# A change to a kernel

A Trainium2 kernel in raw Bass. Each change is traced through the code before it is run; then its result is given, and at the end why.

## The inputs

From the reference program:

~~~python
kernel_name = 'mk_xattn_ffn_d2_seqx_r8_1f18a5'
~~~

The reference program's inputs, by name, type and shape:

~~~text
x: float32 [8, 128, 128]
ctx_768: float32 [8, 128, 96]
L0_xattn_Wq: float32 [128, 128]
L0_xattn_bq: float32 [128]
L0_xattn_Wkv: float32 [256, 96]
L0_xattn_bkv: float32 [256]
L0_xattn_Wo: float32 [128, 128]
L0_xattn_bo: float32 [128]
L0_ffn_router_w: float32 [8, 128]
L0_ffn_expert_fc: float32 [8, 128, 512]
L0_ffn_expert_proj: float32 [8, 128, 512]
L1_xattn_Wq: float32 [128, 128]
L1_xattn_bq: float32 [128]
L1_xattn_Wk: float32 [96, 128]
L1_xattn_bk: float32 [128]
L1_xattn_Wv: float32 [96, 128]
L1_xattn_bv: float32 [128]
L1_xattn_Wo: float32 [128, 128]
L1_xattn_bo: float32 [128]
L1_ffn_Wg: float32 [128, 8]
L1_ffn_bg: float32 [8]
L1_ffn_W1: float32 [8, 128, 256]
L1_ffn_b1: float32 [8, 256]
L1_ffn_W2: float32 [8, 256, 128]
L1_ffn_b2: float32 [8, 128]
~~~

## The kernel

This version passes the check below. Parts that the changes do not touch are left out, as marked.

~~~python
# ... lines 1 to 6 stand in the diff
E = 8
F0, F1 = 4 * D, 2 * D
N = B * L
P = 128
C0, C1 = F0 // P, F1 // P
TILES = (N + E * (P - 1)) // P
XS_PARTS = [(0, 2), (2, 8), (8, TILES)]
# ... lines 14 to 25 stand in the diff
        out[name] = (at, at + n)
        at += n
    return out, at
A_AT, A_N = columns(A_COLS)
R_AT, R_N = columns(R_COLS)
def build(nc, x_in, ctx_in, wa_in, wr_in, fc_in, proj_in, w1_in, w2_in, b2_in, out):
    fp32, bf16, i32 = mybir.dt.float32, mybir.dt.bfloat16, mybir.dt.int32
    ALU, ACT, AX = mybir.AluOpType, mybir.ActivationFunctionType, mybir.AxisListType.X
    AXY = mybir.AxisListType.XY
# ... lines 35 to 37 left out
    with ctx:
        def sb(name, shape, dt=fp32):
            return ctx.enter_context(nc.sbuf_tensor(name, shape, dt))
        def sem(name):
            return ctx.enter_context(nc.semaphore(name))
        ident = sb("ident", [P, P])
# ... lines 44 to 52 stand in the diff
        upto = sb("upto", [P, E, E])
        tile_no = sb("tile_no", [P, TILES])
        wa = sb("wa", [P, A_N])
        wr = sb("wr", [P, R_N])
        ctxT = sb("ctxT", [DC, B * M])
        fc = sb("fc", [P, E, F0])
# ... lines 59 to 62 left out
        def wcol(layer, name):
            if layer == 0 and name in A_AT:
                lo, hi = A_AT[name]
                return wa[:, lo:hi]
            lo, hi = R_AT[name + str(layer) if name in ("wo", "bo") else name]
            return wr[:, lo:hi]
# ... lines 69 to 85 stand in the diff
        OT = sb("OT", [P, B, L])
        stats = sb("stats", [P, B, 6])
# ... lines 88 to 90 left out
        qk_sums = sb("qk_sums", [P, 16])
        ctxsum = sb("ctxsum", [DC, B])
        vmean = sb("vmean", [P, B])
        tn2 = sb("tn2", [P, 16])
        nan_rows = sb("nan_rows", [P, 1])
        nan_any = sb("nan_any", [P, 1], i32)
# ... lines 97 to 123 left out
        gates = sb("gates", [P, B, E])
        gT = sb("gT", [E, B, L])
# ... lines 126 to 132 stand in the diff
        dve_const = sem("dve_const")
        dve_chain, act_chain, pool_chain = sem("dve_chain"), sem("act_chain"), sem("pool_chain")
# ... lines 135 to 146 stand in the diff
            sem(n) for n in ("scattered", "xsT_ps", "xsT_sb", "fc_rdy", "h_ps", "h_relu", "h_sq", "yt_ps", "yt_sb"))
        lg1_ps, lg1_sub, lg1_exp, gates_rdy, gT_ps, gT_sb, b2_ps, b2_added = (
            sem(n) for n in ("lg1_ps", "lg1_sub", "lg1_exp", "gates_rdy", "gT_ps", "gT_sb", "b2_ps", "b2_added"))
        up_ps, hT_rdy, dn_ps, x_exp = (sem(n) for n in ("up_ps", "hT_rdy", "dn_ps", "x_exp"))
        s_out = sem("s_out")
        xs_in = [sem(f"xs_in{i}") for i in range(len(XS_PARTS))]
# ... lines 153 to 161 stand in the diff
            sp.dma_start(ctxT[:], ctx_in).then_inc(s_ctx, 16)
            sp.dma_start(wa[:, 0:A_FIRST], wa_in[:, 0:A_FIRST]).then_inc(s_wa, 16)
            sp.dma_start(wa[:, A_FIRST:A_N], wa_in[:, A_FIRST:A_N]).then_inc(s_wq, 16)
            sp.dma_start(wr[:], wr_in).then_inc(s_wr, 16)
            sp.dma_start(proj[:], proj_in).then_inc(s_fc, 16)
            sp.dma_start(b2[:], b2_in).then_inc(s_b2, 16)
            sp.dma_start(w1[:, 0, :], w1_in[0]).then_inc(s_w12[0], 16)
            sp.dma_start(w2[:, 0], w2_in[0]).then_inc(s_w12[0], 16)
            sp.dma_start(w1[:, 1, :], w1_in[1]).then_inc(s_w12[1], 16)
            sp.dma_start(w2[:, 1], w2_in[1]).then_inc(s_w12[1], 16)
# ... lines 172 to 194 stand in the diff
                sp.dma_start(w2[:, e % 2], w2_in[e]).then_inc(s_w12[e % 2], 16)
            for half in range(2):
                sp.wait_ge(x_exp, 2 * (E - 1) + half + 1)
                sp.dma_start(out.rearrange("(b t) d -> t b d", t=L)[:, 4 * half:4 * half + 4, :],
                             xr[:, 4 * half:4 * half + 4, :]).then_inc(s_out, 16)
            sp.wait_ge(s_out, 32)
        @block.gpsimd
        def _(pool):
            count = [0]
            def link(ins):
                count[0] += 1
                ins.then_inc(pool_chain, 1)
                pool.wait_ge(pool_chain, count[0])
# ... lines 208 to 211 left out
            nc.gpsimd.memset(zeros[:], 0.0).then_inc(pool_const, 1)
# ... lines 213 to 222 left out
            def rsqrt(k, half):
                pool.wait_ge(ln_var, 2 * k + half + 1)
                sl = slice(4 * half, 4 * half + 4)
                nc.gpsimd.tensor_tensor(rstd[:, sl], ve[:, sl], minus_half[:, sl], ALU.pow).then_inc(ln_rstd, 1)
            def add_bo(layer, k):
                pool.wait_ge(s_wr, 16)
                for half in range(2):
                    pool.wait_ge(ln_norm, 2 * k + half + 1)
                    sl = slice(4 * half, 4 * half + 4)
                    nc.gpsimd.tensor_tensor(xr[:, sl, :], xr[:, sl, :],
                                            wcol(layer, "bo").unsqueeze(1).to_broadcast([P, 4, D]),
                                            ALU.add).then_inc(bo_added, 1)
# ... lines 235 to 247 left out
            for b in range(B):
                pool.indirect_dma_start(yg[:, b, :], None, slots_y,
                                        bass.IndirectOffsetOnAxis(slot_i[:, b:b + 1], 0)).then_inc(gathered[b], 16)
                if b == 5:
# ... lines 252 to 258 stand in the diff
            act.dma_start(xr[:], x_in.rearrange("(b t) d -> t b d", t=L)).then_inc(s_x, 16)
            count = [0]
            def link(ins):
                count[0] += 1
                ins.then_inc(act_chain, 1)
                act.wait_ge(act_chain, count[0])
            def ln_evac(k):
                for half in range(2):
                    act.wait_ge(ln_tr, 2 * k + half + 1)
                    if k == 1 and half == 0:
                        act.wait_ge(q_ps, 8)
                    if k == 2 and half == 0:
                        act.wait_ge(lg_ps, 1)
# ... lines 272 to 333 stand in the diff
                expert = act.value_load(eid[0:1, t:t + 1], min_val=0, max_val=E - 1)
                if t >= 2:
# ... lines 336 to 342 stand in the diff
            fc_copy(1)
            for t in range(TILES):
                act.wait_ge(h_ps, t + 1)
                if t >= 2:
                    act.wait_ge(h_sq, t - 1)
                nc.scalar.activation(hr[:, t % 2, :], ps[:, t % 2, :], ACT.Relu).then_inc(h_relu, 1)
# ... lines 349 to 355 stand in the diff
            nc.scalar.activation(pr[:], lg[:], ACT.Exp, scale=1.0 / TEMP).then_inc(lg1_exp, 1)
            def gates_evac():
                act.wait_ge(gT_ps, 1)
                nc.scalar.activation(gT[:].rearrange("p b l -> p (b l)"), ps[0:E, 6:8, :].rearrange("p a n -> p (a n)"),
                                     ACT.Copy).then_inc(gT_sb, 1)
            for e in range(E):
                act.wait_ge(s_w12[e % 2], 32 * (e // 2 + 1))
                for half in range(2):
                    for c in range(C1):
# ... lines 365 to 367 left out
                        nc.scalar.activation(hT[:, half, c, :], ps[:, 2 * half + c, :], ACT.Gelu,
                                             bias=w1[:, e % 2, F1 + c:F1 + c + 1]).then_inc(hT_rdy, 1)
# ... lines 370 to 372 left out
        def _(dve):
            count = [0]
            def link(ins):
                count[0] += 1
                ins.then_inc(dve_chain, 1)
                dve.wait_ge(dve_chain, count[0])
            def ln_stats(k, half):
                bs = range(4 * half, 4 * half + 4)
                sl = slice(4 * half, 4 * half + 4)
# ... lines 382 to 387 left out
                nc.vector.tensor_scalar(ve[:, sl], mv[:, sl, 1], LN_EPS, None, ALU.add).then_inc(ln_var, 1)
# ... lines 389 to 398 left out
            def v_evac(layer, bank):
                dve.wait_ge(v_ps, layer + 1)
                src = ps[:, bank:bank + 2, :].rearrange("p k (q g x) -> p (k q) g x", g=4, x=16)
                dst = vaug[:].rearrange("p b (c j g) x -> p (b c) j g x", c=2, j=2)
                for j in range(2):
# ... lines 404 to 425 stand in the diff
                    link(nc.vector.reciprocal(rc[:, b % 2, :].rearrange("p (q j) -> p q j", j=2), t[:, :, 16:18]))
                    if layer * B + b >= 2:
                        dve.wait_ge(a_ps, layer * B + b - 1)
                    nc.vector.tensor_tensor(
                        att[:, b % 2, :].rearrange("p (q j d) -> p q j d", j=2, d=DH),
                        t[:, :, 0:16].rearrange("p q (j d) -> p q j d", d=DH),
                        rc[:, b % 2, :].rearrange("p (q j) -> p q j", j=2).unsqueeze(3).to_broadcast([P, 8, 2, DH]),
                        ALU.mult).then_inc(att_sb, 1)
                def ot(b):
                    dve.wait_ge(a_ps, BB(layer, b))
                    ins = nc.vector.tensor_scalar(OT[:, b, :], ps[:, 7, 256:384], wcol(layer, "bv"), None, ALU.add)
                    if layer == 1:
                        link(ins)
                        ins = nc.vector.copy_predicated(OT[:, b, :], nan_any[:, 0:1].to_broadcast([P, L]),
                                                        vmean[:, b:b + 1].to_broadcast([P, L]))
                    ins.then_inc(ot_sb, 1)
                def add_and_stats(half):
# ... lines 443 to 465 stand in the diff
                ln_normalise(2 * layer + 1, 1)
            def guard():
                link(nc.vector.tensor_tensor(tn2[:], qk_sums[:], qk_sums[:], ALU.not_equal))
# ... lines 469 to 489 stand in the diff
                link(nc.vector.tensor_tensor(eq[:], eq[:], rank_down[:].unsqueeze(1).to_broadcast([P, B, E]), ALU.mult))
                link(nc.vector.tensor_reduce(lgm[:], eq[:], axis=AX, op=ALU.max))
                return nc.vector.tensor_tensor(onehot[:], eq[:], lgm[:].unsqueeze(2).to_broadcast([P, B, E]), ALU.is_equal)
            link(nc.vector.memset(vaug[:], 0.0))
            va = vaug[:].rearrange("p b (c j g) x -> p (b c) j g x", c=2, j=2)
# ... lines 495 to 526 stand in the diff
            first_max(lg, m1, oh).then_inc(oh_rdy, 1)
            dve.wait_ge(cum_ps, 1)
            link(nc.vector.tensor_scalar(tiles_i[:], ps[:, 7, 64:72], float(P - 1), None, ALU.add))
# ... lines 530 to 535 left out
            link(nc.vector.tensor_tensor(oh2[:], ps[:, 7, 0:64].rearrange("p (b e) -> p b e", e=E),
                                         base[:].unsqueeze(1).to_broadcast([P, B, E]), ALU.add))
            link(nc.vector.tensor_tensor(oh2[:], oh2[:], oh[:], ALU.mult))
            link(nc.vector.tensor_reduce(slot_f[:], oh2[:], axis=AX, op=ALU.add))
            nc.vector.tensor_copy(slot_i[:], slot_f[:]).then_inc(slot_rdy, 1)
            link(nc.vector.tensor_tensor(cmp[:], ends[:].unsqueeze(1).to_broadcast([P, TILES, E]),
# ... lines 542 to 548 stand in the diff
            def xsT_evac(t):
                dve.wait_ge(xsT_ps, t + 1)
# ... lines 551 to 553 left out
            def y_evac(t):
# ... lines 555 to 557 left out
                nc.vector.tensor_copy(ys[:, t % 2, :], ps[:, 3, 0:D]).then_inc(yt_sb, 1)
            xsT_evac(0)
            for t in range(TILES):
# ... lines 561 to 565 left out
                nc.vector.tensor_tensor(h2[:, t % 2, :], hr[:, t % 2, :], hr[:, t % 2, :], ALU.mult).then_inc(h_sq, 1)
# ... lines 567 to 569 left out
            for half in range(2):
                for b in range(4 * half, 4 * half + 4):
                    dve.wait_ge(gathered[b], 16)
                    ins = nc.vector.tensor_tensor(xr[:, b, :], xr[:, b, :], yg[:, b, :], ALU.add)
                link(ins)
# ... lines 575 to 581 stand in the diff
                                         wcol(1, "bg").unsqueeze(1).to_broadcast([P, B, E]), ALU.add))
            link(nc.vector.tensor_reduce(m1[:], lg[:], axis=AX, op=ALU.max))
            nc.vector.tensor_tensor(lg[:], lg[:], m1[:].unsqueeze(2).to_broadcast([P, B, E]), ALU.subtract).then_inc(lg1_sub, 1)
# ... lines 585 to 616 left out
        def _(pe):
            mm = nc.tensor.matmul
            def k_proj(layer, bank):
                for i in range(8):
                    half, k = i // 4, i % 4
                    if i >= 4:
                        pe.wait_ge(k_sb, 8 * layer + i - 3)
                    mm(ps[:, bank + k, :], wcol(layer, "wk")[0:DC, P * k:P * k + P],
                       ctxT[:, 512 * half:512 * half + 512], start=True, stop=True).then_inc(k_ps, 1)
# ... lines 626 to 630 left out
            def ln_transpose(k):
                for half in range(2):
                    pe.wait_ge(ln_norm, 2 * k + half + 1)
                    for i in range(4):
                        ins = nc.tensor.transpose(ps[:, 4 + half, 128 * i:128 * i + 128], xn[:, 4 * half + i, :], ident[:])
                    ins.then_inc(ln_tr, 1)
            def q_proj(layer):
                for i in range(8):
                    half, k = i // 4, i % 4
                    if k == 0:
                        pe.wait_ge(ln_xT, 4 * layer + half + 1)
                    if i >= 4:
                        pe.wait_ge(q_sb, 8 * layer + i - 3)
# ... lines 644 to 687 stand in the diff
                def a_transpose(b):
                    pe.wait_ge(att_sb, BB(layer, b))
# ... lines 690 to 729 stand in the diff
            pe.wait_ge(s_wa, 16)
            k_proj(0, 0)
            v_proj(0, 6)
            pe.wait_ge(pool_const, CONSTS)
            ln_transpose(0)
            pe.wait_ge(k_sb, 8)
# ... lines 736 to 742 stand in the diff
                if b % 4 == 0:
                    pe.wait_ge(ln_xT, 3 + b // 4)
                ins = mm(ps[:, 6, E * b:E * b + E], xT[:, L * b:L * b + L], wcol(0, "rw"), start=True, stop=True)
# ... lines 746 to 756 left out
            pe.wait_ge(k_sb, 16)
            v_proj(1, 6)
            def xs_transpose(t):
# ... lines 760 to 764 left out
                nc.tensor.transpose(ps[:, 2, 0:P], xs[:, t, :], ident[:]).then_inc(xsT_ps, 1)
# ... lines 766 to 792 left out
            down(TILES - 1)
# ... lines 794 to 801 stand in the diff
                if b % 4 == 0:
                    pe.wait_ge(ln_xT, 7 + b // 4)
                ins = mm(ps[:, 6, E * b:E * b + E], xT[:, L * b:L * b + L], wcol(1, "wg"), start=True, stop=True)
# ... lines 805 to 845 left out
def kernel(**inputs):
    import numpy as np
    import concourse.bacc as bacc
    from concourse.bass_utils import run_bass_kernel_spmd
    def get(name):
        return np.asarray(inputs[name])
    def rows(a):
# ... lines 853 to 880 stand in the diff
        ctxT=get("ctx_768").reshape(B * M, DC).T,
        wa=np.concatenate([layer0[n] for n in A_COLS], axis=1),
        wr=np.concatenate([rest[n] for n in R_COLS], axis=1),
        fc=get("L0_ffn_expert_fc").transpose(1, 0, 2),
# ... lines 885 to 897 left out
~~~

## The check

Each version is built for the chip and then run in the instruction-level simulator with its race detector on. The run must end, and the outputs must be finite and agree with the reference within bounds. A version can fail by a data race, a semaphore race, a deadlock, NaN or inf, wrong values, a read of memory that it has not written, or a refusal by the build. The simulator fills memory that was never written with NaN and refuses most reads of bytes that still belong to an earlier tile. The race detector takes semaphore waits and drains, with what follows from them, as order. Queue order serves between TensorE's matmuls and transposes, except in the row-tile case below; on another engine it does not order a compute instruction's write after an earlier compute instruction's read, whatever the distance. It also counts as data races, when nothing orders them, two engines on one PSUM bank and 32-partition quadrant, reads included; two matmuls from different row tiles of one tiling mode into one bank and quadrant; and two Pool instructions in which different Q7 cores both read or both write the same 16 partitions, the cores being counted from each operand's start partition. A wait on an engine's compute instruction covers its earlier compute instructions. Most reads of SBUF or PSUM bytes last written under another tensor's name are refused, padding included.

## Change 1, to the kernel above

~~~diff
--- before.py
+++ after.py
@@ -1,6 +1,7 @@
 import concourse.bass as bass
 from concourse import mybir
 from contextlib import ExitStack
+import math
 B, L, D = 8, 128, 128
 M, DC = 128, 96
 H, DH = 16, 8
@@ -14,12 +15,19 @@
 SCALE = float(DH) ** -0.5
 CLAMP = 10000.0 / SCALE
 TEMP = 5.0
+LAG = 5
+VLAG = LAG + 1
+STEPS = 2 * B + LAG + 3
+PTR = 8
+TRR = 4
+FLOOR = 2.0 ** -96
+FLOOR_SHIFT = -CLAMP + 96 * math.log(2.0) / SCALE
 GATE_EPS = 1e-9
 LN_EPS = 1e-5
-A_COLS = dict(wk=512, wv=128, bk=4, bkl=4, bv=1, bq=4, bql=4, wq=512)
-R_COLS = dict(wo0=128, bo0=128, rw=8, wk=512, wv=128, wq=512, bq=4, bql=4, bk=4, bkl=4, bv=1, wo1=128, bo1=128,
+A_COLS = dict(wk=512, wv=128, bk=4, bv=1, bq=4, wq=512)
+R_COLS = dict(wo0=128, bo0=128, rw=8, wk=512, wv=128, wq=512, bq=4, bk=4, bv=1, wo1=128, bo1=128,
               wg=8, bg=8)
-A_FIRST = 512 + 128 + 4 + 4 + 1
+A_FIRST = 512 + 128 + 4 + 1
 def columns(sizes):
     at, out = 0, {}
     for name, n in sizes.items():
@@ -44,9 +52,8 @@
         ones_bf = sb("ones_bf", [P, P], bf16)
         ones = sb("ones", [P, P])
         before = sb("before", [P, P], bf16)
-        head_rows = sb("head_rows", [P, 4])
-        lo_q = sb("lo_q", [P, 1])
-        lo_k = sb("lo_k", [P, 1])
+        shift_row = sb("shift_row", [P, 1])
+        bk4 = sb("bk4", [P, 2, 4])
         zeros = sb("zeros", [P, D])
         minus_half = sb("minus_half", [P, B])
         rank_down = sb("rank_down", [P, E])
@@ -69,17 +76,14 @@
         xr = sb("xr", [P, B, D])
         xn = sb("xn", [P, B, D])
         xT = sb("xT", [P, N])
-        f32r = mybir.dt.float32r
-        qk4 = sb("qk4", [P, 4, N], f32r)
-        k4 = [fc[:].rearrange("p e f -> p (e f)").rearrange("p (k n) -> p k n", k=4).bitcast(f32r), qk4]
-        split = sb("split", [P, 2, 512], f32r)
-        kmask = sb("kmask", [P, 4, B, 4, M], f32r)
+        q4 = sb("q4", [P, 4, N])
+        k4 = sb("k4", [P, 4, N])
         vaug = sb("vaug", [P, B, H, 32])
         work = sb("work", [P, 4096])
         work2 = sb("work2", [P, 2048])
-        S_sb = work[:].rearrange("p (b u n) -> p b u n", b=2, u=2)
         mx = sb("mx", [P, B, H])
-        PT = work2[:].rearrange("p (k n) -> p k n", k=4)
+        mT = sb("mT", [H, TRR, L])
+        PT = sb("PT", [P, PTR, 512])
         osb = sb("osb", [P, 2, 256])
         rc = sb("rc", [P, 2, H])
         att = sb("att", [P, 2, D])
@@ -126,7 +130,6 @@
         hT = work2[:].rearrange("p (h c n) -> p h c n", h=2, c=C1)
         ps = ctx.enter_context(nc.psum_tensor("ps", [P, 8, 512], fp32))
         s_x, s_ctx, s_wa, s_wq, s_wr = sem("s_x"), sem("s_ctx"), sem("s_wa"), sem("s_wq"), sem("s_wr")
-        qk_hi = sem("qk_hi")
         s_fc, s_b2, s_zero = sem("s_fc"), sem("s_b2"), sem("s_zero")
         s_w12 = [sem("s_w12_0"), sem("s_w12_1")]
         pool_const = sem("pool_const")
@@ -135,12 +138,13 @@
         ln_var, ln_rstd, ln_norm, ln_tr, ln_xT = (sem(n) for n in ("ln_var", "ln_rstd", "ln_norm", "ln_tr", "ln_xT"))
         bo_added = sem("bo_added")
         k_ps, k_sb, v_ps, v_sb, q_ps, q_sb = (sem(n) for n in ("k_ps", "k_sb", "v_ps", "v_sb", "q_ps", "q_sb"))
-        kmask_dve, kmask_act, kmask_dma = sem("kmask_dve"), sem("kmask_act"), sem("kmask_dma")
-        guard_in, guard_cnt, guard_tot = (
-            sem(n) for n in ("guard_in", "guard_cnt", "guard_tot"))
-        s_ps, s_sub, p_rdy, pt_ps, pt_sb, o_ps, o_sb, t_ps, att_sb, a_ps, ot_sb, y_ps, x_attn = (
-            sem(n) for n in ("s_ps", "s_sub", "p_rdy", "pt_ps", "pt_sb", "o_ps", "o_sb", "t_ps", "att_sb",
-                             "a_ps", "ot_sb", "y_ps", "x_attn"))
+        guard_in, guard_cnt, guard_tot, guard_done = (
+            sem(n) for n in ("guard_in", "guard_cnt", "guard_tot", "guard_done"))
+        s_ps, s_top, top_clip, m_ps, m_sb = (sem(n) for n in ("s_ps", "s_top", "top_clip", "m_ps", "m_sb"))
+        t_row = [sem(f"t_row{i}") for i in range(TRR)]
+        st_ps, p_exp, p_clamp = sem("st_ps"), sem("p_exp"), sem("p_clamp")
+        o_ps, o_sb, t_ps, att_sb, a_ps, ot_sb, y_ps = (
+            sem(n) for n in ("o_ps", "o_sb", "t_ps", "att_sb", "a_ps", "ot_sb", "y_ps"))
         lg_ps, oh_rdy, cum_ps, slot_rdy, eid_rdy = (
             sem(n) for n in ("lg_ps", "oh_rdy", "cum_ps", "slot_rdy", "eid_rdy"))
         scattered, xsT_ps, xsT_sb, fc_rdy, h_ps, h_relu, h_sq, yt_ps, yt_sb = (
@@ -153,9 +157,9 @@
         y_out = [sem(f"y_out{i}") for i in range(2)]
         gathered = [sem(f"gathered{b}") for b in range(B)]
         CONSTS = 6
-        BU = lambda l, b, u: (l * B + b) * 2 + u + 1
-        BK = lambda l, b, k: (l * B + b) * 4 + k + 1
+        SB = lambda l, j: 4 * B * l + j + 1
         BB = lambda l, b: l * B + b + 1
+        y_bank = lambda half: (4 * B + half) % 3
         block = ctx.enter_context(nc.Block())
         @block.sync
         def _(sp):
@@ -172,23 +176,21 @@
             sp.wait_ge(pool_const, CONSTS)
             sp.dma_start(slots_x.rearrange("(t p) d -> p t d", p=P),
                          zeros[:].unsqueeze(1).to_broadcast([P, TILES, D])).then_inc(s_zero, 16)
-            sp.wait_ge(kmask_dve, 2)
-            sp.wait_ge(kmask_act, 2)
             sp.dma_start(fc[:], fc_in).then_inc(s_fc, 16)
+            def shift_rows(layer):
+                for b in range(B):
+                    sp.wait_ge(m_sb, BB(layer, b))
+                    for k in range(4):
+                        sp.dma_start(q4[DH:P:32, k, L * b:L * b + L],
+                                     mT[4 * k:4 * k + 4, b % TRR, :]).then_inc(t_row[b % TRR], 16)
+            shift_rows(0)
             sp.wait_ge(scattered, 16 * B)
             for i, (lo, hi) in enumerate(XS_PARTS):
                 sp.dma_start(xs[:, lo:hi, :], slots_x.rearrange("(t p) d -> p t d", p=P)[:, lo:hi, :]).then_inc(xs_in[i], 16)
-            sp.wait_ge(k_sb, 16)
-            sp.wait_ge(s_ps, BU(0, B - 1, 1))
-            def keys_in(i):
-                sp.dma_start(kmask[DH * i:DH * (i + 1), :, :, i % 4, :].rearrange("p k b m -> p (k b) m").bitcast(fp32),
-                             k4[1][DH * i:DH * (i + 1), :, :].rearrange("p k (b m) -> p (k b) m", m=M).bitcast(fp32))\
-                    .then_inc(kmask_dma, 16)
-            keys_in(H - 1)
             for t in range(TILES):
-                keys_in(t)
                 sp.wait_ge(yt_sb, t + 1)
                 sp.dma_start(slots_y[t * P:(t + 1) * P, :], ys[:, t % 2, :]).then_inc(y_out[t % 2], 16)
+            shift_rows(1)
             for e in range(2, E):
                 sp.wait_ge(dn_ps, 2 * (e - 1))
                 sp.dma_start(w1[:, e % 2, :], w1_in[e]).then_inc(s_w12[e % 2], 16)
@@ -252,7 +254,11 @@
                     rsqrt(2, 0)
             rsqrt(2, 1)
             add_bo(1, 2)
-            rsqrt(3, 0)
+            for j in range(4 * B):
+                if j == 4 * B - 4:
+                    rsqrt(3, 0)
+                pool.wait_ge(p_exp, SB(1, j))
+                nc.gpsimd.tensor_scalar(PT[:, j % PTR, :], PT[:, j % PTR, :], 1.0, FLOOR, ALU.min, ALU.max).then_inc(p_clamp, 1)
             rsqrt(3, 1)
         @block.scalar
         def _(act):
@@ -272,62 +278,49 @@
                     if k == 3 and half == 0:
                         act.wait_ge(q_ps, 16)
                     nc.scalar.activation(xT[:, 512 * half:512 * half + 512], ps[:, 4 + half, :], ACT.Copy).then_inc(ln_xT, 1)
-            def hi_parts(layer, is_k, bank):
-                produced = k_ps if is_k else q_ps
-                mask, bias = (lo_k, wcol(layer, "bkl")) if is_k else (lo_q, wcol(layer, "bql"))
+            def heads_evac(layer, is_k, bank):
+                made, done = (k_ps, k_sb) if is_k else (q_ps, q_sb)
+                bias = bk4[:, layer, :] if is_k else wcol(layer, "bq")
+                dst = k4 if is_k else q4
                 for i in range(8):
-                    act.wait_ge(produced, 8 * layer + i + 1)
-                    n = 16 * layer + (0 if is_k else 8) + i
-                    if n >= 2:
-                        of_q, before_layer, at = (n - 2) // 8 % 2, (n - 2) // 16, (n - 2) % 8
-                        act.wait_ge(q_sb if of_q else k_sb, 8 * before_layer + at + 1)
-                    nc.scalar.activation(split[:, n % 2, :], ps[:, bank + i % 4, :], ACT.Identity,
-                                         scale=mask[:, 0:1], bias=bias[:, i % 4:i % 4 + 1],
-                                         accum_out=qk_sums[:, n % 16:n % 16 + 1]).then_inc(qk_hi, 1)
+                    act.wait_ge(made, 8 * layer + i + 1)
+                    half, k = i // 4, i % 4
+                    at = i if is_k else 8 + i
+                    nc.scalar.activation(dst[:, k, 512 * half:512 * half + 512], ps[:, bank + k, :], ACT.Identity,
+                                         bias=bias[:, k:k + 1],
+                                         accum_out=qk_sums[:, at:at + 1] if layer else None).then_inc(done, 1)
             def attention(layer):
-                def exp(b, u):
-                    act.wait_ge(s_sub, BU(layer, b, u))
-                    z = S_sb[:, b % 2, u, :]
-                    if layer == 0:
-                        nc.scalar.activation(z, z, ACT.Exp, scale=SCALE).then_inc(p_rdy, 1)
-                    else:
-                        link(nc.scalar.activation(z, z, ACT.Relu, scale=-1.0))
-                        nc.scalar.activation(z, z, ACT.Exp, scale=-SCALE).then_inc(p_rdy, 1)
-                def pt_evac(b, k):
-                    act.wait_ge(pt_ps, BK(layer, b, k))
-                    if layer + b > 0:
-                        act.wait_ge(o_ps, 4 * (layer * B + b - 1) + k + 1)
-                    nc.scalar.activation(PT[:, k, :], ps[:, 4 + k % 2, :], ACT.Copy).then_inc(pt_sb, 1)
+                def exp(j):
+                    act.wait_ge(st_ps, SB(layer, j))
+                    if SB(layer, j) > PTR:
+                        act.wait_ge(o_ps, SB(layer, j) - PTR)
+                    nc.scalar.activation(PT[:, j % PTR, :], ps[:, 3 + j % 3, :], ACT.Exp, scale=SCALE).then_inc(p_exp, 1)
+                def top_evac(b):
+                    act.wait_ge(m_ps, BB(layer, b))
+                    if BB(layer, b) > TRR:
+                        act.wait_ge(t_row[b % TRR], 64 * ((BB(layer, b) - 1) // TRR))
+                    nc.scalar.activation(mT[:, b % TRR, :], ps[0:H, 7, 384:512], ACT.Copy).then_inc(m_sb, 1)
                 def o_evac(b):
-                    act.wait_ge(o_ps, 4 * (layer * B + b) + 4)
+                    act.wait_ge(o_ps, SB(layer, 4 * b + 3))
                     if layer * B + b >= 2:
                         act.wait_ge(t_ps, layer * B + b - 1)
                     nc.scalar.activation(osb[:, b % 2, :], ps[:, 6, 0:256], ACT.Copy).then_inc(o_sb, 1)
-                exp(0, 0)
-                exp(0, 1)
-                for b in range(B):
-                    for u in range(2):
-                        pt_evac(b, 2 * u)
-                        pt_evac(b, 2 * u + 1)
-                        if b + 1 < B:
-                            exp(b + 1, u)
-                    o_evac(b)
+                for n in range(STEPS):
+                    m = n - LAG
+                    if 0 <= m < 2 * B:
+                        exp(2 * m)
+                    if n % 2 == 0 and 2 <= n <= 2 * B:
+                        top_evac(n // 2 - 1)
+                    if 0 <= m < 2 * B:
+                        exp(2 * m + 1)
+                    b, last = divmod(n - VLAG, 2)
+                    if last and 0 <= b < B:
+                        o_evac(b)
             act.wait_ge(s_wa, 16)
             act.wait_ge(dve_const, 1)
-            hi_parts(0, True, 0)
+            heads_evac(0, True, 0)
             ln_evac(0)
-            for half in range(2):
-                act.wait_ge(k_sb, 4 * half + 4)
-                for k in range(4):
-                    for g in range(2, 4):
-                        ins = nc.scalar.activation(kmask[:, k, 4 * half:4 * half + 4, g, :],
-                                                   k4[0][:, k, 512 * half:512 * half + 512].bitcast(fp32)
-                                                   .rearrange("p (b m) -> p b m", m=M),
-                                                   ACT.Copy, scale=head_rows[:, g:g + 1])
-                ins.then_inc(kmask_act, 1)
-                if half == 0:
-                    act.wait_ge(s_wq, 16)
-                    hi_parts(0, False, 0)
+            heads_evac(0, False, 0)
             attention(0)
             ln_evac(1)
             def fc_copy(t):
@@ -336,7 +329,7 @@
                     act.wait_ge(h_ps, t - 1)
                 nc.scalar.activation(fcb[:, t % 2, :], fc[:, bass.ds(expert, 1), :].rearrange("p a f -> p (a f)"),
                                      ACT.Copy).then_inc(fc_rdy, 1)
-            hi_parts(1, True, 4)
+            heads_evac(1, True, 4)
             act.wait_ge(eid_rdy, 1)
             act.wait_ge(s_fc, 32)
             fc_copy(0)
@@ -349,7 +342,7 @@
                 if t + 2 < TILES:
                     fc_copy(t + 2)
             ln_evac(2)
-            hi_parts(1, False, 0)
+            heads_evac(1, False, 0)
             attention(1)
             ln_evac(3)
             act.wait_ge(lg1_sub, 1)
@@ -404,22 +397,15 @@
                     ins = nc.vector.tensor_copy(dst[:, :, j, :, 8 * j:8 * j + 8], src[:, :, :, 8 * j:8 * j + 8])
                 ins.then_inc(v_sb, 1)
             def attention(layer):
-                def scores(b, u):
-                    dve.wait_ge(s_ps, BU(layer, b, u))
-                    s = ps[:, 2 * u:2 * u + 2, :].rearrange("p k (h m) -> p (k h) m", m=M)
-                    top = mx[:, b, 8 * u:8 * u + 8]
-                    link(nc.vector.tensor_reduce(top, s, axis=AX, op=ALU.max))
-                    if layer == 1:
-                        link(nc.vector.tensor_scalar(top, top, -CLAMP, CLAMP, ALU.max, ALU.min))
-                    if b >= 2:
-                        dve.wait_ge(pt_ps, BK(layer, b - 2, 2 * u + 1))
-                    z = S_sb[:, b % 2, u, :].rearrange("p (h m) -> p h m", m=M)
-                    topb = top.unsqueeze(2).to_broadcast([P, 8, M])
-                    if layer == 0:
-                        ins = nc.vector.tensor_tensor(z, s, topb, ALU.subtract)
-                    else:
-                        ins = nc.vector.scalar_tensor_tensor(z, s, -CLAMP, topb, ALU.max, ALU.subtract)
-                    ins.then_inc(s_sub, 1)
+                def tops(j):
+                    dve.wait_ge(s_ps, SB(layer, j))
+                    b, g = divmod(j, 4)
+                    nc.vector.tensor_reduce(mx[:, b, g:H:4], ps[:, j % 3, :].rearrange("p (k m) -> p k m", m=M),
+                                            axis=AX, op=ALU.max).then_inc(s_top, 1)
+                def clip_tops(b):
+                    dve.wait_ge(s_top, SB(layer, 4 * b + 3))
+                    link(nc.vector.tensor_scalar(mx[:, b, :], mx[:, b, :], -CLAMP, CLAMP, ALU.max, ALU.min))
+                    nc.vector.tensor_scalar(mx[:, b, :], mx[:, b, :], FLOOR_SHIFT, None, ALU.max).then_inc(top_clip, 1)
                 def norm(b):
                     dve.wait_ge(t_ps, BB(layer, b))
                     t = ps[:, 7, 0:256].rearrange("p (q x) -> p q x", x=32)
@@ -443,23 +429,23 @@
                     dve.wait_ge(y_ps, 2 * layer + half + 1)
                     dve.wait_ge(bo_added, 2 * layer + half + 1)
                     sl = slice(4 * half, 4 * half + 4)
-                    link(nc.vector.tensor_tensor(xr[:, sl, :], ps[:, half, :].rearrange("p (b d) -> p b d", b=4),
+                    link(nc.vector.tensor_tensor(xr[:, sl, :], ps[:, y_bank(half), :].rearrange("p (b d) -> p b d", b=4),
                                                  xr[:, sl, :], ALU.add))
                     ln_stats(2 * layer + 1, half)
-                scores(0, 0)
-                scores(0, 1)
-                if layer == 1:
-                    guard()
-                for b in range(B + 1):
-                    if b + 1 < B:
-                        scores(b + 1, 0)
-                    if b > 0:
-                        norm(b - 1)
-                    if b + 1 < B:
-                        scores(b + 1, 1)
-                    if b > 0:
-                        ot(b - 1)
-                    if b == B - 1:
+                for n in range(STEPS):
+                    if n < 2 * B:
+                        tops(2 * n)
+                        tops(2 * n + 1)
+                    if layer == 1 and n == 0:
+                        guard()
+                    b, odd = divmod(n, 2)
+                    if layer == 1 and odd and b < B:
+                        clip_tops(b)
+                    if not odd and VLAG + 2 <= n <= VLAG + 2 * B:
+                        norm((n - VLAG - 2) // 2)
+                    if odd and VLAG + 3 <= n <= VLAG + 1 + 2 * B:
+                        ot((n - VLAG - 3) // 2)
+                    if n == VLAG + 11:
                         add_and_stats(0)
                 ln_normalise(2 * layer + 1, 0)
                 add_and_stats(1)
@@ -469,21 +455,8 @@
                 nc.vector.tensor_reduce(nan_rows[:], tn2[:], axis=AX, op=ALU.add).then_inc(guard_cnt, 1)
                 dve.wait_ge(guard_tot, 1)
                 nc.vector.tensor_scalar(vmean[:], ps[:, 7, B:2 * B], 1.0 / M, wcol(1, "bv"), ALU.mult, ALU.add)
-                link(nc.vector.tensor_scalar(nan_any[:], ps[:, 7, 16:17], 0.5, None, ALU.is_gt))
-            def parts(layer, is_k, bank):
-                bias = wcol(layer, "bk" if is_k else "bq")
-                dst = k4[layer] if is_k else qk4
-                for i in range(8):
-                    n = 16 * layer + (0 if is_k else 8) + i
-                    dve.wait_ge(qk_hi, n + 1)
-                    if n == 24:
-                        dve.wait_ge(kmask_dma, 16 * H)
-                    if n == 16:
-                        dve.wait_ge(s_ps, BU(0, B - 1, 1))
-                    half, k = i // 4, i % 4
-                    nc.vector.scalar_tensor_tensor(dst[:, k, 512 * half:512 * half + 512], ps[:, bank + k, :],
-                                                   bias[:, k:k + 1], split[:, n % 2, :].bitcast(fp32),
-                                                   ALU.add, ALU.subtract).then_inc(k_sb if is_k else q_sb, 1)
+                nc.vector.tensor_scalar(nan_any[:], ps[:, 7, 16:17], 0.5, None, ALU.is_gt).then_inc(guard_done, 1)
+                dve.wait_ge(guard_done, 1)
             def first_max(src, top, onehot):
                 link(nc.vector.tensor_reduce(top[:], src[:], axis=AX, op=ALU.max))
                 link(nc.vector.tensor_tensor(eq[:], src[:], top[:].unsqueeze(2).to_broadcast([P, B, E]), ALU.is_equal))
@@ -495,32 +468,18 @@
             for j in range(2):
                 nc.vector.memset(va[:, :, j, :, 16 + j:17 + j], 1.0)
             dve.wait_ge(pool_const, 1)
-            nc.vector.tensor_reduce(head_rows[:], ident[:].rearrange("p (t g d) -> p g t d", t=4, g=4), axis=AXY,
-                                    op=ALU.add)
-            nc.vector.tensor_reduce(lo_q[:], ident[:, 64:128], axis=AX, op=ALU.add)
-            nc.vector.tensor_reduce(lo_k[:], ident[:].rearrange("p (a t r) -> p t a r", a=2, t=2)[:, 1], axis=AXY,
-                                    op=ALU.add).then_inc(dve_const, 1)
-            dve.wait_ge(dve_const, 1)
+            link(nc.vector.tensor_reduce(shift_row[:], ident[:, DH:P:32], axis=AX, op=ALU.add))
+            dve.wait_ge(s_wa, 16)
+            nc.vector.tensor_scalar(bk4[:, 0, :], wcol(0, "bk"), shift_row[:, 0:1], None, ALU.subtract).then_inc(dve_const, 1)
             dve.wait_ge(s_x, 16)
             ln_stats(0, 0)
             ln_stats(0, 1)
             dve.wait_ge(s_wa, 16)
-            parts(0, True, 0)
             ln_normalise(0, 0)
             ln_normalise(0, 1)
-            for half in range(2):
-                for k in range(4):
-                    for g in range(2):
-                        ins = nc.vector.tensor_scalar(kmask[:, k, 4 * half:4 * half + 4, g, :],
-                                                      k4[0][:, k, 512 * half:512 * half + 512].bitcast(fp32)
-                                                      .rearrange("p (b m) -> p b m", m=M),
-                                                      head_rows[:, g:g + 1], None, ALU.mult)
-                ins.then_inc(kmask_dve, 1)
-                if half == 0:
-                    v_evac(0, 6)
-                    dve.wait_ge(s_wq, 16)
-                    parts(0, False, 0)
-            dve.wait_ge(s_wa, 16)
+            dve.wait_ge(s_wr, 16)
+            nc.vector.tensor_scalar(bk4[:, 1, :], wcol(1, "bk"), shift_row[:, 0:1], None, ALU.subtract).then_inc(dve_const, 1)
+            v_evac(0, 6)
             attention(0)
             dve.wait_ge(lg_ps, 1)
             link(nc.vector.tensor_copy(lg[:], ps[:, 6, 0:64].rearrange("p (b e) -> p b e", e=E)))
@@ -542,7 +501,6 @@
                                          tile_no[:].unsqueeze(2).to_broadcast([P, TILES, E]), ALU.is_le))
             link(nc.vector.tensor_reduce(eid_f[:], cmp[:], axis=AX, op=ALU.add))
             nc.vector.tensor_scalar(eid[:], eid_f[:], float(E - 1), None, ALU.min).then_inc(eid_rdy, 1)
-            parts(1, True, 4)
             v_evac(1, 6)
             nc.vector.tensor_reduce(ctxsum[:], ctxT[:].rearrange("p (b m) -> p b m", m=M), axis=AX,
                                     op=ALU.add).then_inc(guard_in, 1)
@@ -575,7 +533,6 @@
                 ln_stats(2, half)
             ln_normalise(2, 0)
             ln_normalise(2, 1)
-            parts(1, False, 0)
             attention(1)
             dve.wait_ge(lg1_ps, 1)
             link(nc.vector.tensor_tensor(lg[:], ps[:, 6, 0:64].rearrange("p (b e) -> p b e", e=E),
@@ -644,44 +601,61 @@
                     mm(ps[:, k, :], wcol(layer, "wq")[:, P * k:P * k + P], xT[:, 512 * half:512 * half + 512],
                        start=True, stop=True).then_inc(q_ps, 1)
             def attention(layer):
-                def scores(b, u):
-                    if b % 4 == 0 and u == 0:
-                        pe.wait_ge(q_sb, 8 * layer + 4 * (b // 4) + 4)
-                        if layer == 0:
-                            pe.wait_ge(kmask_dve, b // 4 + 1)
-                            pe.wait_ge(kmask_act, b // 4 + 1)
-                    if b > 0:
-                        pe.wait_ge(s_sub, BU(layer, b - 1, u))
-                    for i in range(2):
-                        k = 2 * u + i
-                        ins = mm(ps[:, k, :], qk4[:, k, L * b:L * b + L],
-                                 kmask[:, k, b, :, :].rearrange("p g m -> p (g m)"), start=True, stop=True)
-                    ins.then_inc(s_ps, 1)
-                def p_transpose(b, k):
-                    pe.wait_ge(p_rdy, BU(layer, b, k // 2))
-                    if b > 0 or k >= 2:
-                        pe.wait_ge(pt_sb, BK(layer, b, k) - 2)
-                    for g in range(4):
-                        at = 512 * (k % 2) + 128 * g
-                        ins = nc.tensor.transpose(ps[:, 4 + k % 2, 128 * g:128 * g + 128],
-                                                  S_sb[:, b % 2, k // 2, at:at + 128], ident[:])
-                    ins.then_inc(pt_ps, 1)
-                def values(b, k):
-                    pe.wait_ge(pt_sb, BK(layer, b, k))
-                    if b == 0 and k == 0:
-                        pe.wait_ge(v_sb, layer + 1)
-                    if b > 0 and k == 0:
-                        pe.wait_ge(o_sb, layer * B + b)
-                    c, j = k // 2, k % 2
-                    for g in range(4):
-                        ins = mm(ps[32 * g:32 * g + 32, 6, 128 * c:128 * c + 128], vaug[:, b, 4 * k + g, :],
-                                 PT[:, k, 128 * g:128 * g + 128], start=(j == 0), stop=(j == 1),
-                                 tile_position=(0, 32 * g))
+                def scores(n):
+                    b, u = divmod(n, 2)
+                    if u == 0 and b % 4 == 0:
+                        pe.wait_ge(q_sb, 8 * layer + b + 4)
+                    if n >= 2:
+                        pe.wait_ge(s_top, SB(layer, 2 * n - 2))
+                def scores_t(m):
+                    b, u = divmod(m, 2)
+                    if u == 0:
+                        pe.wait_ge(t_row[b % TRR], 64 * ((BB(layer, b) - 1) // TRR + 1))
+                    if m >= 2:
+                        pe.wait_ge(p_exp, SB(layer, 2 * m - 2))
+                def score(n, i, k):
+                    b, u = divmod(n, 2)
+                    r = 32 * (2 * u + i)
+                    ins = mm(ps[:, (2 * n + i) % 3, P * k:P * k + P], q4[r:r + DH, k, L * b:L * b + L],
+                             k4[r:r + DH, k, M * b:M * b + M], start=True, stop=True, tile_position=(r, 0))
+                    if k == 3:
+                        ins.then_inc(s_ps, 1)
+                def score_t(m, i, k):
+                    b, u = divmod(m, 2)
+                    r = 32 * (2 * u + i)
+                    ins = mm(ps[:, 3 + (2 * m + i) % 3, P * k:P * k + P], k4[r:r + DH + 1, k, M * b:M * b + M],
+                             q4[r:r + DH + 1, k, L * b:L * b + L], start=True, stop=True, tile_position=(r, 0))
+                    if k == 3:
+                        ins.then_inc(st_ps, 1)
+                def top_transpose(b):
+                    if layer == 0:
+                        pe.wait_ge(s_top, SB(layer, 4 * b + 3))
+                    else:
+                        pe.wait_ge(top_clip, b + 1)
+                    at = b - 4
+                    if at >= 0:
+                        pe.wait_ge(ot_sb, BB(layer, at))
+                    nc.tensor.transpose(ps[0:H, 7, 384:512], mx[:, b, :], ident[:]).then_inc(m_ps, 1)
+                def values(j):
+                    b, g = divmod(j, 4)
+                    c, first = g // 2, g % 2 == 0
+                    pe.wait_ge(p_exp if layer == 0 else p_clamp, SB(0, j))
+                    if g == 0:
+                        if b == 0:
+                            pe.wait_ge(v_sb, layer + 1)
+                        else:
+                            pe.wait_ge(o_sb, BB(layer, b - 1))
+                    for k in range(4):
+                        ins = mm(ps[32 * k:32 * k + 32, 6, 128 * c:128 * c + 128], vaug[:, b, 4 * g + k, :],
+                                 PT[:, j % PTR, 128 * k:128 * k + 128], start=first, stop=not first,
+                                 tile_position=(0, 32 * k))
                     ins.then_inc(o_ps, 1)
                 def o_transpose(b):
                     pe.wait_ge(o_sb, BB(layer, b))
-                    if layer * B + b > 0:
-                        pe.wait_ge(ot_sb, layer * B + b)
+                    if b + 4 <= B:
+                        pe.wait_ge(m_sb, BB(layer, b + 3))
+                    if b > 0:
+                        pe.wait_ge(ot_sb, BB(layer, b - 1))
                     for c in range(2):
                         ins = nc.tensor.transpose(ps[:, 7, 128 * c:128 * c + 128], osb[:, b % 2, 128 * c:128 * c + 128], ident[:])
                     ins.then_inc(t_ps, 1)
@@ -690,40 +664,43 @@
                     nc.tensor.transpose(ps[:, 7, 256:384], att[:, b % 2, :], ident[:]).then_inc(a_ps, 1)
                 def out_proj(half):
                     pe.wait_ge(s_wr, 16)
-                    pe.wait_ge(s_sub, BU(layer, B - 1, 0))
+                    pe.wait_ge(s_top, SB(layer, 4 * B - 3 + half))
                     pe.wait_ge(ot_sb, BB(layer, 4 * half + 3))
                     for i in range(4):
-                        ins = mm(ps[:, half, 128 * i:128 * i + 128], OT[:, 4 * half + i, :], wcol(layer, "wo"),
+                        ins = mm(ps[:, y_bank(half), 128 * i:128 * i + 128], OT[:, 4 * half + i, :], wcol(layer, "wo"),
                                  start=True, stop=True)
                     ins.then_inc(y_ps, 1)
-                scores(0, 0)
-                scores(0, 1)
-                if layer == 1:
-                    pe.wait_ge(guard_in, 1)
-                    mm(ps[:, 7, B:2 * B], wcol(1, "wv")[0:DC, :], ctxsum[:], start=True, stop=True)
-                    pe.wait_ge(guard_cnt, 1)
-                    mm(ps[:, 7, 16:17], ones[:], nan_rows[:], start=True, stop=True).then_inc(guard_tot, 1)
-                for b in range(B + 1):
-                    if b + 1 < B:
-                        scores(b + 1, 0)
-                    if b < B:
-                        p_transpose(b, 0)
-                        p_transpose(b, 1)
-                        values(b, 0)
-                    if b + 1 < B:
-                        scores(b + 1, 1)
-                    if b > 0:
-                        o_transpose(b - 1)
-                    if b < B:
-                        p_transpose(b, 2)
-                        values(b, 1)
-                        p_transpose(b, 3)
-                        values(b, 2)
-                    if b > 0:
-                        a_transpose(b - 1)
-                    if b < B:
-                        values(b, 3)
-                    if b == B - 1:
+                for n in range(STEPS):
+                    m = n - LAG
+                    if n < 2 * B:
+                        scores(n)
+                    if 0 <= m < 2 * B:
+                        scores_t(m)
+                    for k in range(4):
+                        for i in range(2):
+                            if n < 2 * B:
+                                score(n, i, k)
+                        for i in range(2):
+                            if 0 <= m < 2 * B:
+                                score_t(m, i, k)
+                    if layer == 1 and n == 0:
+                        pe.wait_ge(guard_in, 1)
+                        mm(ps[:, 7, B:2 * B], wcol(1, "wv")[0:DC, :], ctxsum[:], start=True, stop=True)
+                        pe.wait_ge(guard_cnt, 1)
+                        mm(ps[:, 7, 16:17], ones[:], nan_rows[:], start=True, stop=True).then_inc(guard_tot, 1)
+                    odd = n % 2
+                    if odd and VLAG + 3 <= n <= VLAG + 1 + 2 * B:
+                        a_transpose((n - VLAG - 3) // 2)
+                    if not odd and 2 <= n <= 2 * B:
+                        if layer == 1 and n == 2:
+                            pe.wait_ge(guard_done, 1)
+                        top_transpose(n // 2 - 1)
+                    if 0 <= n - VLAG < 2 * B:
+                        values(2 * (n - VLAG))
+                        values(2 * (n - VLAG) + 1)
+                    if not odd and VLAG + 2 <= n <= VLAG + 2 * B:
+                        o_transpose((n - VLAG - 2) // 2)
+                    if n == VLAG + 10:
                         out_proj(0)
                 out_proj(1)
             pe.wait_ge(s_ctx, 16)
@@ -736,7 +713,6 @@
             pe.wait_ge(s_wq, 16)
             q_proj(0)
             pe.wait_ge(v_sb, 1)
-            pe.wait_ge(q_sb, 8)
             attention(0)
             ln_transpose(1)
             for b in range(B):
@@ -794,8 +770,6 @@
             pe.wait_ge(v_sb, 2)
             ln_transpose(2)
             q_proj(1)
-            pe.wait_ge(kmask_dma, 16 * H)
-            pe.wait_ge(q_sb, 16)
             attention(1)
             ln_transpose(3)
             for b in range(B):
@@ -853,28 +827,28 @@
         out = np.zeros((P, a.shape[1]), a.dtype)
         out[:a.shape[0]] = a
         return out
-    def quads(a):
-        a = a.reshape(a.shape[0], 4, 1, 32)
-        return np.broadcast_to(a, (a.shape[0], 4, 4, 32)).reshape(a.shape[0], 512)
-    def bias4(a, rows_of=(0, 1, 2, 3)):
+    def spaced(a):
+        out = np.zeros((a.shape[0], 4, 4, 32), a.dtype)
+        out[..., 0:DH] = a.reshape(a.shape[0], 4, 4, DH)
+        return out.reshape(a.shape[0], 512)
+    def bias4(a):
         out = np.zeros((4, 32, 4), a.dtype)
-        for t in rows_of:
-            out[t] = a.reshape(4, 32).T
+        out[:, 0:DH, :] = a.reshape(4, 4, DH).transpose(1, 2, 0)
         return out.reshape(P, 4)
     def spread(a):
         return np.broadcast_to(a[None, :], (P, a.shape[0]))
-    vperm = np.array([DH * (8 * c + 4 * j + g) + d for c in range(2) for g in range(4) for j in range(2) for d in range(DH)])
+    vperm = np.array([DH * (4 * k + 2 * c + j) + d for c in range(2) for k in range(4) for j in range(2) for d in range(DH)])
     kv = get("L0_xattn_Wkv").reshape(H, 2, DH, DC)
     bkv = get("L0_xattn_bkv").reshape(H, 2, DH)
     layer0 = dict(
-        wk=quads(rows(kv[:, 0].reshape(D, DC).T)), wv=rows(kv[:, 1].reshape(D, DC)[vperm].T),
-        wq=quads(get("L0_xattn_Wq").T), bq=bias4(get("L0_xattn_bq")), bql=bias4(get("L0_xattn_bq"), (2, 3)),
-        bk=bias4(bkv[:, 0].reshape(D)), bkl=bias4(bkv[:, 0].reshape(D), (1, 3)), bv=bkv[:, 1].reshape(D)[vperm][:, None])
+        wk=spaced(rows(kv[:, 0].reshape(D, DC).T)), wv=rows(kv[:, 1].reshape(D, DC)[vperm].T),
+        wq=spaced(get("L0_xattn_Wq").T), bq=bias4(get("L0_xattn_bq")),
+        bk=bias4(bkv[:, 0].reshape(D)), bv=bkv[:, 1].reshape(D)[vperm][:, None])
     rest = dict(
         wo0=get("L0_xattn_Wo").T[vperm], bo0=spread(get("L0_xattn_bo")), rw=get("L0_ffn_router_w").T,
-        wk=quads(rows(get("L1_xattn_Wk"))), wv=rows(get("L1_xattn_Wv")[:, vperm]), wq=quads(get("L1_xattn_Wq")),
-        bq=bias4(get("L1_xattn_bq")), bql=bias4(get("L1_xattn_bq"), (2, 3)),
-        bk=bias4(get("L1_xattn_bk")), bkl=bias4(get("L1_xattn_bk"), (1, 3)), bv=get("L1_xattn_bv")[vperm][:, None],
+        wk=spaced(rows(get("L1_xattn_Wk"))), wv=rows(get("L1_xattn_Wv")[:, vperm]), wq=spaced(get("L1_xattn_Wq")),
+        bq=bias4(get("L1_xattn_bq")),
+        bk=bias4(get("L1_xattn_bk")), bv=get("L1_xattn_bv")[vperm][:, None],
         wo1=get("L1_xattn_Wo")[vperm], bo1=spread(get("L1_xattn_bo")), wg=get("L1_ffn_Wg"), bg=spread(get("L1_ffn_bg")))
     arrays = dict(
         x=get("x").reshape(N, D),
~~~

### Trace

1. The hunks, in order.
 - Constants: LAG=5, VLAG=6, STEPS=24, PTR=8, TRR=4, FLOOR. Column tables lose `bkl`, `bql`; A_FIRST is 645.
 - SBUF: `shift_row`, `bk4`, `q4`, `k4`, `mT`, `PT` are new; `qk4`, `split`, `kmask`, `S_sb` and the masks go.
 - Semaphores: `qk_hi`, `kmask_*`, `s_sub`, `p_rdy`, `pt_*`, `x_attn` go; `s_top`, `top_clip`, `m_ps`, `m_sb`, `t_row`, `st_ps`, `p_exp`, `p_clamp`, `guard_done` come.
 - SP: `shift_rows` writes row 8 of each group of `q4`; `keys_in` goes.
 - Pool: a clamp of `PT` in layer 1.
 - ACT: `heads_evac` evacuates q and k; `exp` reads banks 3-5; `top_evac` and `o_evac`.
 - DVE: `tops` reads banks 0-2; `clip_tops`; a new `attention` loop; `bk4` is built.
 - PE: scores use row tiles 0/32/64/96; banks 0-2 and 3-5 rotate; `pe.wait_ge(q_sb, 8)` and `pe.wait_ge(q_sb, 16)` are removed.
 - Host: `spaced`, `bias4`, `vperm` change.

2. Space and operands. `q4` and `k4` take 16 KiB each per partition, `PT` 16 KiB; `kmask` alone was 4·8·4·128·4 = 64 KiB, so use falls. The Pool clamp touches SBUF only. Output columns are 128 per matmul of `score`, `score_t` and `values`. Nothing here looks refused.

3. The shift row. `shift_row` sums `ident[:, DH:P:32]`, giving 1 at partitions 8, 40, 72, 104. `bk4` is `bk` minus that, so k row 8 is -1. q row 8 receives the row maximum, so nine rows give s - max. Head index: `mx[:, b, g:H:4]` holds heads g+4k, `mT[4 * k:4 * k + 4]` goes to partitions 8+32g, and `spaced` puts head 4k+g at group g. They agree. All of q4 and k4 is written by `heads_evac` before this. Closed.

4. Does the lag wait in a circle? `top_transpose(0)` is at n=2, its DMA allows `scores_t(0)` at n=5. `values(0)` is at n=6; `exp(8)` at n=9 needs `o_ps` 1, already issued. `o_transpose(0)` at n=8 needs `m_sb` 4, from `top_transpose(3)` earlier at n=8. `top_transpose(4)` at n=10 needs `ot_sb` 1, made by DVE at n=9 after `a_transpose(0)` at n=9. No cycle appears.

5. `t_row` counts: four DMAs of 16 per b give 64; slot 0 at b=4 waits 64 before `mT` is rewritten, and PE then waits 128. In layer 1, BB(1,0)=9 gives 64·2 = 128 for the evacuation. Increments of different rounds are separated. Closed.

6. Entry to `attention(0)` on PE. The q projection writes `mm(ps[:, k, :], ...)` for i=0..7, banks 0,1,2,3,0,1,2,3; i=7 waits `q_sb` 4. ACT reads them in `heads_evac(0, False, 0)`, i=4 reading bank 0 and making `q_sb` 5. After the change PE has `pe.wait_ge(v_sb, 1)` and then `scores(0)`, whose wait is `pe.wait_ge(q_sb, 8 * layer + b + 4)` = 4. Does anything hold `score(0, 0, 0)`, which writes bank 0, until `q_sb` is 5? `v_sb` comes from DVE `v_evac(0, 6)`, which waits on `v_ps`; the DVE lines ahead of it wait on `pool_const`, `s_x`, `s_wa`, `s_wr`, DVE's own `dve_chain` and the norm chain, and none of these follows the second q half. The removed `pe.wait_ge(q_sb, 8)` was the covering wait. So the write to bank 0 and ACT's read of bank 0 (i=4) are unordered, as are bank 1 with i=5. The Trainium skill's PSUM page says that two engines on one bank and quadrant at once collide and that the hardware does not arbitrate. Here the overwrite could also destroy the projected q before it is copied.

7. Layer 1: `q_sb` target is 8+0+4 = 12 with the wait for 16 removed; the same pair exists for `heads_evac(1, False, 0)`, i=4 on bank 0.

8. Rotation of banks 0-2. `scores(n)` waits only `if n >= 2`. n=0 writes j=0 in bank 0 and j=1 in bank 1. n=1 writes j=2 in bank 2 and j=3 in bank 3%3 = 0. DVE `tops(0)` reads bank 0 for j=0. Is n=1 held? Between steps 0 and 1 in layer 0 PE has no wait: `values`, `top_transpose` and `a_transpose` are all outside their ranges. So j=3 may write bank 0 while `tops(0)` reads it. It also comes from row tile 96 where j=0 used row tile 0; the Trainium skill says that row tiles may not access one bank together. In layer 1 `guard_cnt` follows `guard()` on DVE, which is after `tops(0)` there, so that layer is covered.

9. A middle trip: n=8 writes j=16, 17 in banks 1, 2; former users are j=13, 14; the wait is SB(0,14)=15. Covered. The last, n=15, writes 30, 31 after 27, 28, wait 29. Covered. Only n=1 slips through.

10. Banks 3-5: m=1 writes j=3 in bank 3, whose j=0 is read by ACT `exp(0)`. `if m >= 2` skips the wait, and the first `p_exp` wait, in `values(0)`, stands later in step 6. The `s_top` wait of 11 at n=6 comes from DVE and says nothing of ACT. This pair too is unordered.

11. Remaining places. `out_proj(0)` uses bank 32%3=2, last j=29, wait 30; `out_proj(1)` bank 0, last j=30, wait 31. `values` in layer 1 waits `p_clamp` j+1, made only in layer 1. These hold.

12. Weighing: no build refusal or cycle was found. The unordered PSUM pairs of steps 6, 8 and 10 exist in the wait structure itself, whatever the timing, and the first is met at the opening score matmul of layer 0. The forecast is a data race on PSUM bank 0, between PE's score write and ACT's evacuation of q (or DVE's `tops(0)`).

Verdict before the run: it fails with a data race (chance of passing: 4 in 100).

### Result

The version failed with a data race.

~~~text
PsumBankConflict: PSUM bank conflict (core 0): Activation READ(ps) and the earlier PE WRITE(ps) both use PSUM bank 0, partitions 0-31, and nothing orders them: the earlier instruction is PE instruction #39 and engine Activation is only synchronized with PE instructions through #29.
Prior Instruction I-1977 :  PE Matmult out=[dt.float32@ps_set+384:[[4096, 128], [1, 128]]] in=[dt.float32@k4_set+3072:[[4096, 8], [1, 128]], dt.float32@q4_set+3072:[[4096, 8], [1, 128]]] start_tensor_calc=True stop_tensor_calc=True tile_size=(32, 128) tile_position=(0, 0)  update:S[s_ps]++1
Current Instruction I-395 : ACT Activation wait:S[q_ps]>=5 out=[dt.float32@q4_set+512:[[4096, 128], [1, 512]]] in=[dt.float32@ps_set:[[4096, 128], [1, 512]], dt.float32@wa_set+645:[[1161, 128], [1, 1]], 1, 0] func=ActivationFunctionType.Identity  update:S[q_sb]++1
~~~

## Trying a fix

Step 6: PE #39 is `score(0, 0, 3)`, bank 0; ACT, at `q_ps` 5 and synchronized through PE #29, still reads it. A full `q_sb` wait serves both layers. The patch also mends steps 8 and 10, plus `top_transpose(1)` overwriting bank 7 before `top_evac(0)` finishes reading.

~~~diff
--- before.py
+++ after.py
@@ -605,6 +605,6 @@
                     b, u = divmod(n, 2)
                     if u == 0 and b % 4 == 0:
-                        pe.wait_ge(q_sb, 8 * layer + b + 4)
-                    if n >= 2:
+                        pe.wait_ge(q_sb, 8 * layer + 8)
+                    if n >= 1:
                         pe.wait_ge(s_top, SB(layer, 2 * n - 2))
                 def scores_t(m):
@@ -612,5 +612,5 @@
                     if u == 0:
                         pe.wait_ge(t_row[b % TRR], 64 * ((BB(layer, b) - 1) // TRR + 1))
-                    if m >= 2:
+                    if m >= 1:
                         pe.wait_ge(p_exp, SB(layer, 2 * m - 2))
                 def score(n, i, k):
@@ -636,4 +636,6 @@
                     if at >= 0:
                         pe.wait_ge(ot_sb, BB(layer, at))
+                    elif b > 0:
+                        pe.wait_ge(m_sb, BB(layer, b - 1))
                     nc.tensor.transpose(ps[0:H, 7, 384:512], mx[:, b, :], ident[:]).then_inc(m_ps, 1)
                 def values(j):
~~~

All q evacuations now precede the first score write, and in layer 1 they also precede `guard()`. Counts `SB(layer, 0)` protect the first reuse of banks 0 and 3. The added `m_sb` waits name evacuations from earlier steps, whose inputs PE has already issued, so no circle forms. The main risk is a second fault in left-out lines, such as the wait before layer 1's k projection reuses banks 6 and 7. Chance of passing: 85 in 100.

The patched version passed the check.

The run bears out the three mended score waits and the `m_sb` wait together; none was tested alone, and the patched version was not run on a chip. The patch cures the fault. It gives up overlap between the opening scores and the last q evacuations; the wait at b=4 is redundant, as are the `m_sb` wait for b=2, beside the new `p_exp` wait, and the one for b=3, beside a `p_exp` wait that the failing version had already. The forecast's risk in left-out lines was a guess; no fault showed there.

## Why change 1 failed

The deciding rule comes from the message and the PSUM page: two engines on one bank and quadrant need an order. In the passing kernel `pe.wait_ge(q_sb, 8)` and, for layer 1, `pe.wait_ge(q_sb, 16)` gave it. The patched version restores those counts inside `scores`. A chip is open to harm: a collision error with wrong reads, or q overwritten before it is copied (not run).

The trace in hindsight. The forecast was right, and step 6 decided it: it named the pair that the check reported.

The failing run settles step 6. It does not settle steps 7, 8 and 10 (not run alone), but the code supports them: `q_sb` 12 in layer 1, j=3 in bank 0 at n=1, and j=3 in bank 3 at m=1. The patched version closes them with `q_sb` 16 and with waits that begin at `n >= 1` and `m >= 1`.

The trace missed another pair. In the failing version `top_transpose(1)` and `top_transpose(2)` rewrite `ps[0:H, 7, 384:512]` with nothing that orders them after the previous `top_evac`. `top_transpose(3)` is covered, since the `p_exp` 5 wait of `scores_t(3)` is on `exp(4)`, which follows `top_evac(2)` on ACT. The patched version adds an `m_sb` wait for b=1 to 3. Only b=1 still needs it, because the new `p_exp` 1 wait of `scores_t(1)` is on `exp(0)`, which follows `top_evac(1)`.

The trace also missed a pair in SBUF. In layer 1 `guard()` on DVE reads all 16 columns of `qk_sums`, while ACT writes columns 12 to 15 in `heads_evac(1, False, 0)` for i=4 to 7. In the failing version DVE reaches `guard()` through `s_ps` alone, and PE had waited only for `q_sb` 12, so those writes are not ordered before the read. The `q_sb` 16 wait of the patched version orders them.

To carry over. When a change removes a full-count wait before PSUM banks are reused, list which evacuations the remaining smaller count covers. For a rotation over three banks written two at a time, test the step where the first bank comes round again.
